# A change to a kernel

A Trainium2 kernel in Tile for eight cores. Each change is traced through the code before it is run; then its result is given, and at the end why.

## The inputs

From the reference program:

~~~python
kernel_name = 'mk_perceiver_d1_seqx_r2_d1a2cd'
~~~

The reference program's inputs, by name, type and shape, before any split over the cores:

~~~text
x: bfloat16 [8, 128, 512]
ctx_1024: bfloat16 [8, 2048, 512]
L0_xattn_Wq: bfloat16 [512, 512]
L0_xattn_Wk: bfloat16 [512, 512]
L0_xattn_Wv: bfloat16 [512, 512]
L0_xattn_Wo: bfloat16 [512, 512]
L0_attn_key: bfloat16 [1024, 2, 512]
L0_attn_value: bfloat16 [1024, 2, 512]
L0_attn_in_w: bfloat16 [1536, 512]
L0_attn_in_b: bfloat16 [1536]
L0_attn_out_w: bfloat16 [512, 512]
L0_attn_out_b: bfloat16 [512]
L0_ffn_router_w: bfloat16 [8, 512]
L0_ffn_w1: bfloat16 [8, 512, 2048]
L0_ffn_w2: bfloat16 [8, 2048, 512]
~~~

## The kernel

This version passes the check below.

~~~python
from concourse import mybir
import concourse.bass as bass
from concourse.masks import make_identity
from concourse.kernels.custom_comms.mesh import (
    tile_mesh_allgather_device,
    tile_mesh_einops_device,
)
G8 = [list(range(8))]
BF = mybir.dt.bfloat16
F32 = mybir.dt.float32
F16 = mybir.dt.float16
I32 = mybir.dt.int32
U32 = mybir.dt.uint32
AF = mybir.ActivationFunctionType
OP = mybir.AluOpType
AX = mybir.AxisListType
CORES = ("core_a", "core_b", "hbm")
RND = 1536.0
EPS = 1e-5
SUM_MAX = 2.0**40
CAP = 321
ISQ = 1.0 / (32.0 ** 0.5)
SLOTS = [(0, 128), (128, 128), (256, 65)]
def input_shard_spec():
    return {
        "x": (CORES, None, None),
        "ctx_1024": (CORES, None, None),
        "L0_ffn_w1": (CORES, None, None),
        "L0_ffn_w2": (CORES, None, None),
    }
PIECES = [(0, 256), (256, 256)]
SUMS = {5: 0, 7: 1, 9: 2, 11: 3, 13: 4, 14: 5}
PLAN = [
    ([], [(2, (0, 1)), (2, (2, 3))], []),
    ([], [(3, (0, 1)), (3, (2, 3))], [0]),
    ([2], [(4, (0, 1))], []),
    ([3], [(6, (0,))], [1, 2]),
    ([4], [(4, (2, 3))], []),
    ([5], [], [3, 4]),
    ([6], [(5, (0, 1))], []),
    ([7], [], [5, 6]),
    ([8], [(5, (2, 3))], []),
    ([9], [(6, (1,))], [7, 8]),
    ([10], [(6, (2, 3))], []),
    ([11], [], [9, 10]),
    ([12], [(7, (0, 1))], []),
    ([], [(7, (2, 3))], [11, 12]),
    ([13, 14], [], []),
    ([15], [], [13, 14]),
]
def layer_norm(nc, sb, x, out, cst, tag, parts=1):
    w = 512 // parts
    st = sb.tile([128, parts, 6], F32, name="ln_st_" + tag)
    mv = sb.tile([128, 2], F32, name="ln_mv_" + tag)
    lv = sb.tile([128, 1], F32, name="ln_lv_" + tag)
    rs = sb.tile([128, 1], F32, name="ln_rs_" + tag)
    for i in range(parts):
        nc.vector.bn_stats(st[:, i, :], x[:, i * w : (i + 1) * w])
    nc.vector.bn_aggr(mv[:], st[:])
    nc.scalar.activation(lv[:], mv[:, 1:2], AF.Ln, bias=cst["eps"][:])
    nc.scalar.activation(rs[:], lv[:], AF.Exp, scale=-0.5)
    nc.vector.tensor_scalar(out=out, in0=x, scalar1=mv[:, 0:1], scalar2=rs[:], op0=OP.subtract, op1=OP.mult)
def all_max(tc, sb, m, cols, tag):
    nc = tc.nc
    n, k = m.shape[1], len(cols)
    ag = sb.tile([128, 8, n], F32, name="gm_ag_" + tag)
    tile_mesh_allgather_device(tc, ag[:], m[:], "R p f -> S p R f", replica_groups=G8)
    mr = sb.tile([128, k], F32, name="gm_mr_" + tag)
    for i, (a, b) in enumerate(cols):
        nc.vector.tensor_reduce(out=mr[:, i : i + 1], in_=ag[:, :, a:b], op=OP.max, axis=AX.XY)
    g = sb.tile([128, k], F32, name="gm_" + tag)
    nc.gpsimd.partition_all_reduce(g[:], mr[:], 128, bass.bass_isa.ReduceOp.max)
    return g, ag
def keep_warm(nc, ps_tile, cst, n):
    for _ in range(n):
        nc.tensor.matmul(ps_tile, lhsT=cst["warm"][:, 0:128], rhs=cst["warm"][:, 0:128], start=True, stop=True, skip_group_check=True)
def constants(nc, cp):
    c = {}
    nc.scalar.preload_act_table_set("natural_log_exp_and_others")
    c["warm"] = cp.tile([128, 512], BF, name="warm")
    nc.vector.memset(c["warm"][:], 0.0)
    c["identf"] = cp.tile([128, 128], F32, name="identf")
    make_identity(nc, c["identf"][:])
    c["eps"] = cp.tile([128, 1], F32, name="eps")
    nc.vector.memset(c["eps"][:], EPS)
    c["rnd"] = cp.tile([128, 1], F32, name="rnd")
    nc.vector.memset(c["rnd"][:], RND)
    c["ones32"] = cp.tile([128, 32], BF, name="ones32")
    nc.vector.memset(c["ones32"][:], 1.0)
    c["ones1"] = cp.tile([1, 128], BF, name="ones1")
    nc.vector.memset(c["ones1"][:], 1.0)
    c["one8"] = cp.tile([128, 8], F32, name="one8")
    nc.vector.memset(c["one8"][:], 1.0)
    c["ident"] = cp.tile([128, 128], BF, name="ident")
    nc.vector.tensor_copy(c["ident"][:], c["identf"][:])
    c["ones128"] = cp.tile([128, 128], F32, name="ones128")
    nc.gpsimd.memset(c["ones128"][:], 1.0)
    c["mask_i"] = cp.tile([128, 128], I32, name="mask_i")
    nc.gpsimd.iota(c["mask_i"][:], pattern=[[-1, 128]], base=128, channel_multiplier=1)
    c["keyrow"] = cp.tile([128, 128], F32, name="keyrow")
    nc.gpsimd.iota(c["keyrow"][:], pattern=[[4, 4], [16, 8], [1, 4]], base=0, channel_multiplier=0, allow_small_or_imprecise_dtypes=True)
    c["slot"] = cp.tile([128, CAP], BF, name="slotiota")
    nc.gpsimd.iota(c["slot"][:], pattern=[[1, CAP]], base=-160, channel_multiplier=0, allow_small_or_imprecise_dtypes=True)
    c["two"] = cp.tile([128, 8], F32, name="two")
    nc.vector.memset(c["two"][:], 3e38)
    c["iota8"] = cp.tile([128, 8], F32, name="iota8")
    nc.gpsimd.iota(c["iota8"][:], pattern=[[1, 8]], base=0, channel_multiplier=0, allow_small_or_imprecise_dtypes=True)
    return c
def late_constants(nc, cp, c):
    mi = c["mask_i"]
    nc.vector.tensor_single_scalar(out=mi[:], in_=mi[:], scalar=3, op=OP.bitwise_and)
    mf = cp.tile([128, 128], F32, name="mask_f")
    nc.vector.tensor_copy(mf[:], mi[:])
    c["mk"] = cp.tile([128, 128], BF, name="mk")
    c["mq"] = cp.tile([128, 128], BF, name="mq")
    nc.vector.memset(c["mk"][:], 0.0)
    nc.vector.memset(c["mq"][:], 0.0)
    nc.vector.tensor_scalar(out=c["mk"][0:4, :], in0=mf[0:4, :], scalar1=0.0, scalar2=None, op0=OP.is_equal)
    nc.vector.tensor_scalar(out=c["mq"][0:4, :], in0=mf[0:4, :], scalar1=0.0, scalar2=1e30, op0=OP.is_equal, op1=OP.mult)
    nc.vector.memset(c["mk"][32:33, :], 1.0)
    nc.vector.memset(c["mq"][32:33, :], -1e30)
    kr = c["keyrow"]
    kd = cp.tile([128, 128], F32, name="keydiag")
    nc.vector.tensor_mul(kd[:], kr[:], c["identf"][:])
    kc = cp.tile([128, 1], F32, name="keycol")
    nc.vector.reduce_sum(kc[:], kd[:], axis=AX.X)
    c["before"] = cp.tile([128, 128], BF, name="before")
    nc.vector.tensor_scalar(out=c["before"][:], in0=kr[:], scalar1=kc[:], scalar2=None, op0=OP.is_gt)
def load_my_weights(nc, ins, t, sb, pid):
    t["wn"] = sb.tile([128, 2, 512], BF, name="wn")
    in_w, out_w = ins["L0_attn_in_w"], ins["L0_attn_out_w"]
    nc.sync.dma_start(out=t["wn"][:, 0, :], in_=in_w[bass.ds(pid * 128, 128), :])
    nc.sync.dma_start(out=t["wn"][0:64, 1, :], in_=in_w[bass.ds(pid * 64 + 1024, 64), :])
    nc.sync.dma_start(out=t["wn"][64:128, 1, :], in_=out_w[bass.ds(pid * 64, 64), :])
def load_inputs(tc, ins, kp, sb, pid):
    nc = tc.nc
    t = {}
    def plain(name, shape, src, pool, eng=nc.sync):
        t[name] = pool.tile(shape, BF, name=name)
        eng.dma_start(out=t[name][:], in_=src)
    def trans(name, src, rows, parts, pool):
        t[name] = pool.tile([128, 4, rows], BF, name=name)
        n = rows // parts
        for i in range(parts):
            nc.sync.dma_start_transpose(out=t[name][:, :, i * n : (i + 1) * n], in_=src[i * n : (i + 1) * n, :])
    ctx = ins["ctx_1024"][0]
    plain("x", [128, 512], ins["x"][0], kp, nc.scalar)
    trans("WkT0", ins["L0_xattn_Wk"][0:256, :], 256, 1, sb)
    trans("ctxT0", ctx[0:256, :], 256, 1, sb)
    trans("WkT1", ins["L0_xattn_Wk"][256:512, :], 256, 1, sb)
    trans("ctxT1", ctx[256:512, :], 256, 1, sb)
    trans("WvT", ins["L0_xattn_Wv"][:, :], 512, 1, sb)
    trans("WqT", ins["L0_xattn_Wq"][:, :], 512, 1, sb)
    for c in range(2, 8):
        trans("ctxT%d" % c, ctx[256 * c : 256 * c + 256, :], 256, 1, sb)
        if c == 3:
            load_my_weights(nc, ins, t, sb, pid)
    trans("WoT", ins["L0_xattn_Wo"][:, :], 512, 1, sb)
    plain("rw", [8, 512], ins["L0_ffn_router_w"][:, :], kp)
    plain("ib", [1, 1536], ins["L0_attn_in_b"][:].unsqueeze(0), kp)
    plain("ob", [1, 512], ins["L0_attn_out_b"][:].unsqueeze(0), kp)
    t["w1"] = kp.tile([128, 4, 2048], BF, name="w1")
    t["w2"] = kp.tile([128, 16, 512], BF, name="w2")
    t["w1_src"] = ins["L0_ffn_w1"][0].rearrange("(k p) f -> p k f", p=128)
    t["w2_src"] = ins["L0_ffn_w2"][0].rearrange("(k p) f -> p k f", p=128)
    return t
def cross_attention(tc, t, kp, sb, ps, cst, x1, ext, safe):
    nc = tc.nc
    W = Weights(tc, t, kp, sb, ps, cst)
    KT = [sb.tile([128, 4, 256], BF, name="KT%d" % c) for c in range(8)]
    V = [sb.tile([128, 512], BF, name="V%d" % i) for i in range(16)]
    QT = sb.tile([128, 4, 128], BF, name="QT")
    O = ps.tile([128, 4, 128], F32, name="O")
    PT, A = {}, {}
    mark = sb.tile([128, 1], F32, name="mark")
    rwT = kp.tile([128, 4, 8], BF, name="rwT")
    xn = sb.tile([128, 512], BF, name="xn")
    layer_norm(nc, sb, t["x"][:], xn[:], cst, "a")
    def k_group(c, gs):
        p = ps.tile([128, 512], F32, name="pk", tag="pj", bufs=2)
        for i, g in enumerate(gs):
            for e in range(4):
                nc.tensor.matmul(p[:, i * 256 : (i + 1) * 256], lhsT=t["WkT%d" % (g // 2)][:, e, g % 2 * 128 : g % 2 * 128 + 128], rhs=t["ctxT%d" % c][:, e, :], start=(e == 0), stop=(e == 3))
        nc.vector.tensor_copy(KT[c][:, gs[0] : gs[-1] + 1, :], p[:, 0 : 256 * len(gs)].rearrange("p (g k) -> p g k", g=len(gs)))
    def v_group(i):
        p = ps.tile([128, 512], F32, name="pv", tag="pj", bufs=2)
        o = (i % 2) * 128
        for e in range(4):
            nc.tensor.matmul(p[:], lhsT=t["ctxT%d" % (i // 2)][:, e, o : o + 128], rhs=t["WvT"][:, e, :], start=(e == 0), stop=(e == 3))
        nc.vector.tensor_copy(V[i][:], p[:])
    def scores(i):
        S = ps.tile([128, 4, 512], F32, name="S", tag="S")
        o = (i % 2) * 128
        for g in range(4):
            for j in range(4):
                r = slice(32 * j, 32 * j + 32)
                nc.tensor.matmul(S[:, j, g * 128 : (g + 1) * 128], lhsT=KT[i // 2][r, g, o : o + 128], rhs=QT[r, g, :], start=True, stop=True)
        P = sb.tile([128, 4, 512], BF, name="P", bufs=6)
        nc.scalar.activation(P[:], S[:], AF.Exp, scale=ISQ)
        PT[i] = P
        if i % 2 and i < 12:
            A[i // 2] = sb.tile([128, 4, 512], BF, name="A", tag="A", bufs=3)
            nc.gpsimd.tensor_tensor(out=A[i // 2][:], in0=PT[i - 1][:], in1=P[:], op=OP.add)
    def router():
        prw = ps.tile([128, 4, 8], BF, name="prw", tag="pj", bufs=2)
        for e in range(4):
            nc.tensor.transpose(prw[:, e, :], t["rw"][:, e * 128 : (e + 1) * 128], cst["ident"][0:8, 0:8])
        nc.vector.tensor_copy(rwT[:], prw[:])
    def row_sum(src, first, last):
        for j in range(4):
            nc.tensor.matmul(den[32 * j : 32 * j + 32, :], lhsT=cst["ones32"][:], rhs=src[:, j, :], start=first, stop=last, skip_group_check=True)
    def av(i):
        P = PT[i]
        for g in range(4):
            for j in range(4):
                h = g * 4 + j
                nc.tensor.matmul(O[32 * j : 32 * j + 32, g, :], lhsT=V[i][:, 32 * h : 32 * h + 32], rhs=P[:, j, g * 128 : (g + 1) * 128],
                                 start=(i == 0 and g == 0), stop=(i == 15), skip_group_check=True)
        if 12 <= i < 15:
            row_sum(P, False, False)
        if i in SUMS:
            row_sum(A[SUMS[i]], i == 5, False)
    wp = ps.tile([128, 512], F32, name="wp", tag="pj", bufs=2)
    for i in range(10):
        nc.tensor.matmul(wp[:], lhsT=cst["warm"][:, 0:128], rhs=cst["warm"][:], start=True, stop=True)
    k_group(0, (0, 1))
    k_group(0, (2, 3))
    pt = ps.tile([128, 4, 128], BF, name="pt_a", tag="pj", bufs=2)
    for e in range(4):
        nc.tensor.transpose(pt[:, e, :], xn[:, e * 128 : (e + 1) * 128], cst["ident"][:])
    xnT = sb.tile([128, 4, 128], BF, name="xnT")
    nc.vector.tensor_copy(xnT[:], pt[:])
    k_group(1, (0, 1))
    k_group(1, (2, 3))
    v_group(0)
    pq = ps.tile([128, 4, 128], F32, name="pq", tag="pj", bufs=2)
    for g in range(4):
        for e in range(4):
            nc.tensor.matmul(pq[:, g, :], lhsT=t["WqT"][:, e, g * 128 : (g + 1) * 128], rhs=xnT[:, e, :], start=(e == 0), stop=(e == 3))
    nc.vector.tensor_copy(QT[:], pq[:])
    v_group(1)
    OT = sb.tile([128, 4, 128], BF, name="OT")
    if safe:
        exact_attention(nc, t, sb, ps, cst, KT, V, QT, O, k_group, v_group, W, router)
        nc.vector.tensor_copy(OT[:], O[:])
        nc.vector.memset(ext[:], 1.0)
    else:
        den = ps.tile([128, 512], F32, name="den")
        for i in range(16):
            if i == 3:
                W.max_send()
            scores(i)
            if i == 7:
                W.max_spread()
            if i == 9:
                W.quantise()
            vs, ks, avs = PLAN[i]
            if i >= 13:
                for c, gs in ks:
                    k_group(c, gs)
            if i == 15:
                for n in vs:
                    v_group(n)
            for n in avs:
                av(n)
            if i < 15:
                for n in vs:
                    v_group(n)
            if i < 13:
                for c, gs in ks:
                    k_group(c, gs)
            if i == 8:
                W.max_receive()
            if i == 10:
                router()
            if i == 11:
                W.finish()
                nc.gpsimd.partition_all_reduce(mark[:], cst["eps"][:], 128, bass.bass_isa.ReduceOp.max)
        row_sum(PT[15], False, True)
        av(15)
        wp = ps.tile([128, 4, 512], F32, name="wp2", tag="S")
        keep_warm(nc, wp[:, 0, 0:128], cst, 30)
        lden = sb.tile([128, 512], F32, name="lden")
        rden = sb.tile([128, 512], F32, name="rden")
        nc.scalar.activation(lden[:], den[:], AF.Ln)
        nc.scalar.activation(rden[:], lden[:], AF.Exp, scale=-1.0)
        nc.vector.tensor_copy(mark[:], lden[:, 0:1])
        nc.vector.tensor_reduce(out=ext[:, 0:1], in_=den[:], op=OP.max, axis=AX.X)
        for k in range(2):
            gs = slice(2 * k, 2 * k + 2)
            nc.vector.tensor_tensor(out=OT[:, gs, :], in0=O[:, gs, :], in1=rden[:, 256 * k : 256 * k + 256].rearrange("p (g q) -> p g q", g=2), op=OP.mult)
        nc.vector.tensor_reduce(out=ext[:, 1:2], in_=den[:], op=OP.min, axis=AX.X)
    po = [ps.tile([128, 256], F32, name="po%d" % k, tag="pj", bufs=2) for k in range(2)]
    for gs in ((0, 1), (2, 3)):
        for k in range(2):
            for g in gs:
                nc.tensor.matmul(po[k][:], lhsT=OT[:, g, :], rhs=t["WoT"][:, g, 256 * k : 256 * k + 256], start=(g == 0), stop=(g == 3))
    if not safe:
        keep_warm(nc, wp[:, 0, 0:128], cst, 14)
    for k in range(2):
        h = slice(256 * k, 256 * k + 256)
        nc.vector.tensor_tensor(out=x1[:, h], in0=po[k][:], in1=t["x"][:, h], op=OP.add)
    return rwT, W
def exact_attention(nc, t, sb, ps, cst, KT, V, QT, O, k_group, v_group, W, router):
    for c in range(2, 8):
        k_group(c, (0, 1))
        k_group(c, (2, 3))
    for i in range(2, 16):
        v_group(i)
    router()
    W.max_send()
    W.max_spread()
    W.max_receive()
    W.quantise()
    W.finish()
    for g in range(4):
        for j in range(4):
            h, r = 4 * g + j, slice(32 * j, 32 * j + 32)
            S = ps.tile([128, 4, 512], F32, name="S_rows", tag="S")
            for c in range(8):
                nc.tensor.matmul(S[:, c // 2, c % 2 * 256 : c % 2 * 256 + 256], lhsT=QT[r, g, :], rhs=KT[c][r, g, :], start=(c % 2 == 0), stop=True, skip_group_check=True)
            mx = sb.tile([128, 1], F32, name="row_max", bufs=2)
            nc.vector.tensor_reduce(out=mx[:], in_=S[:], op=OP.max, axis=AX.XY)
            nm = sb.tile([128, 1], F32, name="row_nmax", bufs=2)
            nc.vector.tensor_scalar(out=nm[:], in0=mx[:], scalar1=-ISQ, scalar2=None, op0=OP.mult)
            P = sb.tile([128, 4, 512], BF, name="P", bufs=6)
            dn = sb.tile([128, 1], F32, name="row_den", bufs=2)
            nc.scalar.activation(P[:], S[:], AF.Exp, bias=nm[:], scale=ISQ, accum_out=dn[:])
            rd = sb.tile([128, 1], F32, name="row_rden", bufs=2)
            nc.vector.reciprocal(rd[:], dn[:])
            Pn = sb.tile([128, 4, 512], BF, name="P_rows", tag="A", bufs=3)
            nc.vector.tensor_scalar(out=Pn[:], in0=P[:], scalar1=rd[:], scalar2=None, op0=OP.mult)
            PT = sb.tile([128, 16, 128], BF, name="PT_rows", bufs=2)
            for a in range(4):
                pt = ps.tile([128, 4, 128], BF, name="pt_rows", tag="pj", bufs=2)
                for b in range(4):
                    nc.tensor.transpose(pt[:, b, :], Pn[:, a, b * 128 : (b + 1) * 128], cst["ident"][:])
                nc.vector.tensor_copy(PT[:, 4 * a : 4 * a + 4, :], pt[:])
            for i in range(16):
                nc.tensor.matmul(O[32 * j : 32 * j + 32, g, :], lhsT=V[i][:, 32 * h : 32 * h + 32], rhs=PT[:, i, :], start=(i == 0 and g == 0), stop=(i == 15), skip_group_check=True)
class Weights:
    def __init__(self, tc, t, kp, sb, ps, cst):
        self.tc, self.t, self.kp, self.sb, self.ps, self.cst = tc, t, kp, sb, ps, cst
        nc = tc.nc
        self.ws = kp.tile([128, 2], F32, name="ws")
        self.wi = kp.tile([128, 2], F32, name="wi")
        self.ws8 = kp.tile([128, 1], F32, name="ws8")
        self.wq = kp.tile([128, 8, 4, 256], BF, name="wq")
        self.brow = kp.tile([1, 1536], BF, name="brow")
    def max_send(self):
        nc, sb, t = self.tc.nc, self.sb, self.t
        wm = sb.tile([128, 2], F32, name="wm")
        for a in range(2):
            nc.vector.tensor_reduce(out=wm[:, a : a + 1], in_=t["wn"][:, a, :], op=OP.max, axis=AX.X, apply_absolute_value=True)
        ag = sb.tile([128, 8, 2], F32, name="wm_ag")
        last = ["WkT0", "WkT1", "WqT", "WvT", "WoT"] + ["ctxT%d" % c for c in range(8)]
        for k, name in enumerate(last):
            nc.gpsimd.tensor_copy(ag[:, k // 2, k % 2 : k % 2 + 1], t[name][:, 3, -1:])
        tile_mesh_allgather_device(self.tc, ag[:], wm[:], "R p f -> S p R f", replica_groups=G8)
        self.ag = ag
    def max_spread(self):
        nc, sb, ag, t = self.tc.nc, self.sb, self.ag, self.t
        mr = sb.tile([128, 2], F32, name="wm_mr")
        nc.vector.tensor_reduce(out=mr[:], in_=ag[:].rearrange("p r f -> p f r"), op=OP.max, axis=AX.X)
        dg = sb.tile([128, 2, 128], F32, name="wm_dg")
        for a in range(2):
            nc.scalar.activation(dg[:, a, :], self.cst["identf"][:], AF.Identity, scale=mr[:, a : a + 1])
        self.dg = dg
        for w in ("w1", "w2"):
            nc.scalar.copy(t[w][:, 0, 0:2], mr[:])
            nc.sync.dma_start(out=t[w][:], in_=t[w + "_src"])
    def max_receive(self):
        nc, sb, dg = self.tc.nc, self.sb, self.dg
        pb = self.ps.tile([128, 256], F32, name="wm_pb", tag="pj", bufs=2)
        nc.tensor.matmul(pb[:], lhsT=self.cst["ones128"][:], rhs=dg[:].rearrange("p a q -> p (a q)"), start=True, stop=True)
        mx = sb.tile([128, 2], F32, name="wm_mx")
        nc.vector.tensor_reduce(out=mx[:, 0:1], in_=pb[:, 0:192], op=OP.max, axis=AX.X)
        nc.vector.tensor_reduce(out=mx[:, 1:2], in_=pb[:, 192:256], op=OP.max, axis=AX.X)
        nc.vector.tensor_scalar(out=self.ws[:], in0=mx[:], scalar1=1.0 / 127.0, scalar2=1e-8, op0=OP.mult, op1=OP.max)
        nc.vector.reciprocal(self.wi[:], self.ws[:])
        nc.vector.tensor_scalar(out=self.ws8[:], in0=self.ws[:, 0:1], scalar1=1e8, scalar2=None, op0=OP.mult)
    def quantise(self):
        nc, sb, t = self.tc.nc, self.sb, self.t
        pt = self.ps.tile([128, 4, 2, 128], BF, name="wq_pt", tag="pj", bufs=2)
        for a in range(2):
            for e in range(4):
                nc.tensor.transpose(pt[:, e, a, :], t["wn"][:, a, e * 128 : (e + 1) * 128], self.cst["ident"][:])
        h = sb.tile([128, 4, 256], F16, name="wq_h")
        pv = pt[:].rearrange("p e a i -> p e (a i)")
        for a, b, k in ((0, 192, 0), (192, 256, 1)):
            nc.vector.tensor_scalar(out=h[:, :, a:b], in0=pv[:, :, a:b], scalar1=self.wi[:, k : k + 1], scalar2=RND, op0=OP.mult, op1=OP.add)
        self.mine = sb.tile([128, 1024], BF, name="wq_mine")
        nc.vector.tensor_scalar(out=self.mine[:], in0=h[:].rearrange("p e i -> p (e i)"), scalar1=RND + 127.0, scalar2=RND, op0=OP.min, op1=OP.subtract)
        nc.gpsimd.tensor_scalar(out=self.brow[:], in0=t["ib"][:], scalar1=self.wi[0:1, 0:1], scalar2=None, op0=OP.mult)
    def finish(self):
        tile_mesh_allgather_device(self.tc, self.wq[:].rearrange("p r e i -> p r (e i)"), self.mine[:], "R p f -> S p R f", replica_groups=G8)
    def block(self, w, e, g):
        return self.wq[:, 4 * w + g, e, 0:128]
    def whole(self, w, e):
        return self.wq[:, :, e, 64 * w : 64 * w + 64]
def self_attention(tc, t, W, sb, ps, cst, y1, x2, ext, flag):
    nc = tc.nc
    ws, ws8, brow = W.ws, W.ws8, W.brow
    def tiny(name, dt=F32, n=1):
        return sb.tile([128, n], dt, name=name)
    wt = ps.tile([128, 2, 512], F32, name="wt", tag="SH0")
    k1 = ps.tile([128, 2, 512], F32, name="k1", tag="SH1")
    warm = lambda n: keep_warm(nc, wt[:, 0, 0:128], cst, n)
    m1 = tiny("m1", n=5)
    PX = [ps.tile([128, 512], F32, name="px%d" % w, tag="px%d" % w) for w in range(3)]
    halves = [PX[1][:, 0:256], k1[:, 0, 0:256]]
    block = lambda w, g: PX[0][:, g * 128 : g * 128 + 128] if w == 0 else halves[g // 2][:, g % 2 * 128 : g % 2 * 128 + 128]
    warm(8)
    nc.tensor.matmul(PX[2][:], lhsT=cst["ones1"][:], rhs=brow[:, 1024:1536], start=True, stop=False)
    for w in range(2):
        for g in range(4):
            f0 = w * 512 + g * 128
            nc.tensor.matmul(block(w, g), lhsT=brow[:, f0 : f0 + 128], rhs=cst["ones1"][:], start=(g == 0 or 2 * w == g), stop=False, skip_group_check=True)
    warm(4)
    xn = sb.tile([128, 512], BF, name="xn2")
    layer_norm(nc, sb, y1[:], xn[:], cst, "b")
    pt = ps.tile([128, 4, 128], BF, name="pt_b", tag="tiny")
    for e in range(4):
        nc.tensor.transpose(pt[:, e, :], xn[:, e * 128 : (e + 1) * 128], cst["ident"][:])
    warm(6)
    xnT = sb.tile([128, 4, 128], BF, name="xnT2")
    nc.vector.tensor_copy(xnT[:], pt[:])
    nc.vector.reciprocal(ext[:, 1:2], ext[:, 1:2])
    good = tiny("good")
    nc.vector.tensor_scalar(out=good[:], in0=ext[:, 0:1], scalar1=ext[:, 1:2], scalar2=SUM_MAX, op0=OP.max, op1=OP.is_le)
    nc.vector.tensor_scalar(out=m1[:, 4:5], in0=good[:], scalar1=-1.0, scalar2=1.0, op0=OP.mult, op1=OP.add)
    for e in range(4):
        nc.tensor.matmul(PX[2][:], lhsT=xnT[:, e, :], rhs=W.whole(2, e), start=False, stop=(e == 3))
    nc.vector.tensor_reduce(out=m1[:, 3:4], in_=PX[2][:], op=OP.max, axis=AX.X, apply_absolute_value=True)
    for w in range(2):
        for g in range(4):
            for e in range(4):
                nc.tensor.matmul(block(w, g), lhsT=W.block(w, e, g), rhs=xnT[:, e, :], start=False, stop=(e == 3), skip_group_check=True)
            if w == 1 and g % 2:
                nc.vector.tensor_reduce(out=m1[:, 1 + g // 2 : 2 + g // 2], in_=halves[g // 2], op=OP.max, axis=AX.X, apply_absolute_value=True)
        if w == 0:
            nc.vector.tensor_reduce(out=m1[:, 0:1], in_=PX[0][:], op=OP.max, axis=AX.X, apply_absolute_value=True)
    warm(20)
    gm1, ag1 = all_max(tc, sb, m1, [(0, 4), (0, 1)], "1")
    g1, g1q = gm1[:, 0:1], gm1[:, 1:2]
    warm(36)
    rg = tiny("rg")
    nc.vector.reciprocal(rg[:], g1)
    r = tiny("r")
    nc.vector.tensor_scalar(out=r[:], in0=rg[:], scalar1=127.0, scalar2=ws8[:], op0=OP.mult, op1=OP.min)
    X16 = [sb.tile([128, 512], F16, name="X16_%d" % w) for w in range(3)]
    XI = [sb.tile([128, 512], BF, name="XI%d" % w) for w in range(3)]
    for src, w, h in ((PX[0][:], 0, slice(0, 512)), (halves[0], 1, slice(0, 256)), (halves[1], 1, slice(256, 512)), (PX[2][:], 2, slice(0, 512))):
        nc.scalar.activation(X16[w][:, h], src, AF.Identity, bias=cst["rnd"][:], scale=r[:])
    mq = tiny("mq", F16)
    nc.vector.tensor_scalar(out=mq[:], in0=g1q, scalar1=r[:], scalar2=RND, op0=OP.mult, op1=OP.add)
    sxa = tiny("sxa")
    nc.vector.tensor_scalar(out=sxa[:], in0=g1, scalar1=ws[:, 0:1], scalar2=1.0 / 127.0, op0=OP.mult, op1=OP.mult)
    mqi = tiny("mqi")
    nc.vector.tensor_scalar(out=mqi[:], in0=mq[:], scalar1=-RND, scalar2=None, op0=OP.add)
    sx = tiny("sx")
    nc.vector.tensor_scalar(out=sx[:], in0=sxa[:], scalar1=1e-8, scalar2=None, op0=OP.max)
    rq = tiny("rq")
    nc.vector.reciprocal(rq[:], mqi[:])
    sxq = tiny("sxq")
    nc.vector.tensor_scalar(out=sxq[:], in0=sx[:], scalar1=ISQ * 1e8, scalar2=None, op0=OP.mult)
    rat = tiny("rat")
    nc.vector.tensor_scalar(out=rat[:], in0=rq[:], scalar1=127.0, scalar2=sxq[:], op0=OP.mult, op1=OP.min)
    def whole_number(w):
        nc.vector.tensor_scalar(out=XI[w][:], in0=X16[w][:], scalar1=RND + 127.0, scalar2=RND, op0=OP.min, op1=OP.subtract)
    whole_number(0)
    q16 = sb.tile([128, 512], F16, name="q16")
    nc.vector.tensor_scalar(out=q16[:], in0=XI[0][:], scalar1=rat[:], scalar2=RND, op0=OP.mult, op1=OP.add)
    sqa = tiny("sqa")
    nc.vector.tensor_scalar(out=sqa[:], in0=mqi[:], scalar1=sx[:], scalar2=ISQ / 127.0, op0=OP.mult, op1=OP.mult)
    QI = sb.tile([128, 512], BF, name="QI")
    nc.vector.tensor_scalar(out=QI[:], in0=q16[:], scalar1=RND + 127.0, scalar2=RND, op0=OP.min, op1=OP.subtract)
    whole_number(1)
    sq = tiny("sq")
    nc.vector.tensor_scalar(out=sq[:], in0=sqa[:], scalar1=1e-8, scalar2=None, op0=OP.max)
    sx8 = tiny("sx8")
    nc.vector.tensor_scalar(out=sx8[:], in0=sx[:], scalar1=1e8, scalar2=None, op0=OP.mult)
    ssc = tiny("ssc")
    nc.vector.tensor_scalar(out=ssc[:], in0=sq[:], scalar1=sx[:], scalar2=None, op0=OP.mult)
    whole_number(2)
    if flag is not None:
        fl, bad = tiny("fl"), tiny("bad")
        nc.vector.tensor_reduce(out=fl[:], in_=ag1[:, :, 4:5], op=OP.max, axis=AX.XY)
        nc.gpsimd.partition_all_reduce(bad[:], fl[:], 128, bass.bass_isa.ReduceOp.max)
    S = [ps.tile([128, 2, 512], F32, name="S2_%d" % k, tag="SH%d" % k) for k in range(2)]
    for j in range(4):
        nc.tensor.matmul(S[j // 2][:, j % 2, 0:128], lhsT=cst["mk"][:], rhs=cst["mq"][:], start=True, stop=False, skip_group_check=True)
    for g in range(4):
        for j in range(4):
            rr = slice(32 * j, 32 * j + 32)
            for c in range(4):
                q = slice(g * 128 + 32 * c, g * 128 + 32 * c + 32)
                nc.tensor.matmul(S[j // 2][32 * c : 32 * c + 32, j % 2, 32 * g : 32 * g + 32], lhsT=QI[rr, q], rhs=XI[1][rr, q], start=False, stop=True,
                                 tile_position=(32 * j, 32 * c), skip_group_check=True)
    SM = sb.tile([128, 16, 32], F32, name="SM")
    mxr = tiny("mxr", n=16)
    E = sb.tile([128, 16, 32], BF, name="E")
    sm = tiny("sm", n=16)
    rsm = tiny("rsm", n=16)
    Pn = sb.tile([128, 16, 32], BF, name="Pn")
    PTq = sb.tile([128, 512], BF, name="PTq")
    for hf in range(2):
        hs = slice(8 * hf, 8 * hf + 8)
        Sv = S[hf][:, :, 0:128].rearrange("p j (g k) -> p j g k", g=4)
        nc.vector.tensor_reduce(out=mxr[:, hs].rearrange("p (j g) -> p j g", j=2), in_=Sv, op=OP.max, axis=AX.X)
        nc.vector.tensor_tensor(out=SM[:, hs, :].rearrange("p (j g) k -> p j g k", j=2), in0=Sv,
                                in1=mxr[:, hs].rearrange("p (j g) -> p j g", j=2).unsqueeze(3).to_broadcast([128, 2, 4, 32]), op=OP.subtract)
        nc.scalar.activation(E[:, hs, :], SM[:, hs, :], AF.Exp, scale=ssc[:])
    keep_warm(nc, PX[0][:, 0:128], cst, 50)
    hh = [slice(0, 8), slice(8, 16)]
    for hf, eng in enumerate((nc.vector, nc.vector)):
        nc.vector.reduce_sum(sm[:, hh[hf]], E[:, hh[hf], :], axis=AX.X)
        nc.vector.reciprocal(rsm[:, hh[hf]], sm[:, hh[hf]])
        eng.scalar_tensor_tensor(out=Pn[:, hh[hf], :], in0=E[:, hh[hf], :], scalar=1.0, in1=rsm[:, hh[hf]].unsqueeze(2).to_broadcast([128, 8, 32]), op0=OP.mult, op1=OP.mult)
    for hf in range(2):
        nc.vector.transpose(PTq[:, 256 * hf : 256 * hf + 256], Pn[:, hh[hf], :].rearrange("p h k -> p (h k)"))
    H = [ps.tile([128, 2, 512], F32, name="H2_%d" % k, tag="SH%d" % k) for k in range(2)]
    m2 = tiny("m2", n=2)
    for k in range(2):
        for j in range(4):
            for g in range(4):
                for c in (2 * k, 2 * k + 1):
                    rr = slice(32 * c, 32 * c + 32)
                    h = g * 4 + j
                    o = (j * 4 + g) * 32
                    nc.tensor.matmul(H[k][32 * j : 32 * j + 32, c % 2, 32 * g : 32 * g + 32], lhsT=XI[2][rr, 32 * h : 32 * h + 32], rhs=PTq[rr, o : o + 32], start=True, stop=True,
                                     tile_position=(32 * c, 32 * j), skip_group_check=True)
        nc.vector.tensor_reduce(out=m2[:, k : k + 1], in_=H[k][:, :, 0:128], op=OP.max, axis=AX.XY, apply_absolute_value=True)
    keep_warm(nc, PX[0][:, 0:128], cst, 18)
    g2, _ = all_max(tc, sb, m2, [(0, 2)], "2")
    keep_warm(nc, PX[0][:, 0:128], cst, 24)
    rg2 = tiny("rg2")
    nc.vector.reciprocal(rg2[:], g2[:])
    rh = tiny("rh")
    nc.vector.tensor_scalar(out=rh[:], in0=rg2[:], scalar1=127.0, scalar2=sx8[:], op0=OP.mult, op1=OP.min)
    sh = tiny("sh")
    nc.vector.tensor_scalar(out=sh[:], in0=g2[:], scalar1=sx[:], scalar2=1.0 / 127.0, op0=OP.mult, op1=OP.mult)
    h16 = [sb.tile([128, 2, 4, 32], F16, name="h16_%d" % k) for k in range(2)]
    Hq = [H[k][:, :, 0:128].rearrange("p c (g q) -> p c g q", g=4) for k in range(2)]
    nc.scalar.activation(h16[1][:], Hq[1], AF.Identity, bias=cst["rnd"][:], scale=rh[:])
    nc.vector.tensor_scalar(out=h16[0][:], in0=Hq[0], scalar1=rh[:], scalar2=RND, op0=OP.mult, op1=OP.add)
    so = tiny("so")
    nc.vector.tensor_scalar(out=so[:], in0=sh[:], scalar1=1e-8, scalar2=ws[:, 1:2], op0=OP.max, op1=OP.mult)
    HI = sb.tile([128, 4, 128], BF, name="HI")
    HIv = HI[:].rearrange("p g (c q) -> p g c q", c=4)
    def whole_heads(k):
        nc.vector.tensor_scalar(out=HIv[:, :, 2 * k : 2 * k + 2], in0=h16[k][:].rearrange("p c g q -> p g c q"), scalar1=RND + 127.0, scalar2=RND, op0=OP.min, op1=OP.subtract)
    whole_heads(0)
    rso = tiny("rso")
    nc.vector.reciprocal(rso[:], so[:])
    whole_heads(1)
    orow = sb.tile([1, 512], BF, name="orow")
    nc.scalar.activation(orow[:], t["ob"][:], AF.Identity, scale=rso[0:1, :])
    so8 = tiny("so8")
    nc.vector.tensor_scalar(out=so8[:], in0=so[:], scalar1=1e8, scalar2=None, op0=OP.mult)
    if flag is not None:
        nc.vector.tensor_copy(flag[:], bad[0:1, :])
    py = [ps.tile([128, 256], F32, name="py%d" % i, tag=("px0", "px2")[i]) for i in range(2)]
    m3 = tiny("m3", n=2)
    for i in range(2):
        cs = slice(4 * i, 4 * i + 4)
        for g in range(4):
            nc.tensor.matmul(py[i][:], lhsT=HI[:, g, :], rhs=W.whole(3, g)[:, cs, :], start=(g == 0), stop=False)
    for i in range(2):
        nc.tensor.matmul(py[i][:], lhsT=cst["ones1"][:], rhs=orow[:, 256 * i : 256 * i + 256], start=False, stop=True)
        nc.vector.tensor_reduce(out=m3[:, i : i + 1], in_=py[i][:], op=OP.max, axis=AX.X, apply_absolute_value=True)
    keep_warm(nc, PX[1][:, 0:128], cst, 18)
    g3, _ = all_max(tc, sb, m3, [(0, 2)], "3")
    keep_warm(nc, PX[1][:, 0:128], cst, 60)
    rg3 = tiny("rg3")
    nc.vector.reciprocal(rg3[:], g3[:])
    ry = tiny("ry")
    nc.vector.tensor_scalar(out=ry[:], in0=rg3[:], scalar1=127.0, scalar2=so8[:], op0=OP.mult, op1=OP.min)
    sya = tiny("sya")
    nc.vector.tensor_scalar(out=sya[:], in0=g3[:], scalar1=so[:], scalar2=1.0 / 127.0, op0=OP.mult, op1=OP.mult)
    y16 = sb.tile([128, 512], F16, name="y16")
    YI = sb.tile([128, 512], BF, name="YI")
    a, b = slice(0, 256), slice(256, 512)
    nc.scalar.activation(y16[:, b], py[1][:], AF.Identity, bias=cst["rnd"][:], scale=ry[:])
    nc.vector.tensor_scalar(out=y16[:, a], in0=py[0][:], scalar1=ry[:], scalar2=RND, op0=OP.mult, op1=OP.add)
    sy = tiny("sy")
    nc.vector.tensor_scalar(out=sy[:], in0=sya[:], scalar1=1e-8, scalar2=None, op0=OP.max)
    for h in (a, b):
        nc.vector.tensor_scalar(out=YI[:, h], in0=y16[:, h], scalar1=RND + 127.0, scalar2=RND, op0=OP.min, op1=OP.subtract)
    for h, eng in ((a, nc.vector), (b, nc.vector)):
        eng.scalar_tensor_tensor(out=x2[:, h], in0=YI[:, h], scalar=sy[:], in1=y1[:, h], op0=OP.mult, op1=OP.add)
def route(tc, sb, ps, cst, xc, rs, rwT):
    nc = tc.nc
    pl = ps.tile([128, 8], F32, name="pl", tag="tiny", bufs=1)
    xcT = [sb.tile([128, 2, 128], BF, name="xcT%d" % k) for k in range(2)]
    for k in range(2):
        pt = ps.tile([128, 2, 128], BF, name="pt_c", tag="m", bufs=4)
        for e in range(2):
            nc.tensor.transpose(pt[:, e, :], xc[k][:, e * 128 : (e + 1) * 128], cst["ident"][:])
        nc.vector.tensor_copy(xcT[k][:], pt[:])
    for e in range(4):
        nc.tensor.matmul(pl[:], lhsT=xcT[e // 2][:, e % 2, :], rhs=rwT[:, e, :], start=(e == 0), stop=(e == 3))
    top = sb.tile([128, 8], F32, name="top")
    nc.vector.max(top[:], pl[:])
    two = cst["two"]
    nc.vector.tensor_copy(two[:, 0:2], top[:, 0:2])
    rest = sb.tile([128, 8], F32, name="rest")
    nc.vector.match_replace(out=rest[:], in_to_replace=two[:], in_values=pl[:], imm_value=-3e38)
    M = sb.tile([128, 8, 1], BF, name="M")
    nc.vector.tensor_tensor(out=M[:, :, 0], in0=rest[:], in1=pl[:], op=OP.not_equal)
    nl1 = sb.tile([128, 1], F32, name="nl1")
    nc.vector.tensor_scalar(out=nl1[:], in0=top[:, 0:1], scalar1=rs[:], scalar2=-1.0, op0=OP.mult, op1=OP.mult)
    e2 = sb.tile([128, 1], F32, name="e2")
    nc.scalar.activation(e2[:], top[:, 1:2], AF.Exp, bias=nl1[:], scale=rs[:])
    sw = sb.tile([128, 1], F32, name="sw")
    nc.scalar.activation(sw[:], e2[:], AF.Silu)
    tix = sb.tile([128, 8], U32, name="tix")
    nc.vector.max_index(tix[:], top[:], pl[:])
    return M, (tix, e2)
def gates(nc, sb, cst, tix, e2):
    tif = sb.tile([128, 2], F32, name="tif")
    nc.vector.tensor_copy(tif[:], tix[:, 0:2])
    o0 = sb.tile([128, 8], F32, name="o0")
    nc.vector.tensor_scalar(out=o0[:], in0=cst["iota8"][:], scalar1=tif[:, 0:1], scalar2=None, op0=OP.is_equal)
    o1 = sb.tile([128, 8], F32, name="o1")
    nc.vector.tensor_scalar(out=o1[:], in0=cst["iota8"][:], scalar1=tif[:, 1:2], scalar2=None, op0=OP.is_equal)
    dn = sb.tile([128, 1], F32, name="dn")
    nc.vector.tensor_scalar(out=dn[:], in0=e2[:], scalar1=1.0, scalar2=None, op0=OP.add)
    g0 = sb.tile([128, 1], F32, name="g0")
    nc.vector.reciprocal(g0[:], dn[:])
    o2 = sb.tile([128, 8], F32, name="o2")
    nc.vector.scalar_tensor_tensor(out=o2[:], in0=o1[:], scalar=e2[:], in1=o0[:], op0=OP.mult, op1=OP.add)
    G = sb.tile([128, 8], F32, name="G")
    nc.vector.tensor_scalar(out=G[:], in0=o2[:], scalar1=g0[:], scalar2=None, op0=OP.mult)
    return G
def experts(tc, t, sb, ps, cst, rwT, x2, outs):
    nc = tc.nc
    st = sb.tile([128, 2, 6], F32, name="ln_st_c")
    mv = sb.tile([128, 2], F32, name="ln_mv_c")
    for i in range(2):
        nc.vector.bn_stats(st[:, i, :], x2[:, 256 * i : 256 * i + 256])
    nc.vector.bn_aggr(mv[:], st[:])
    xc = [sb.tile([128, 256], BF, name="xc%d" % k) for k in range(2)]
    for k in range(2):
        nc.vector.tensor_scalar(out=xc[k][:], in0=x2[:, 256 * k : 256 * k + 256], scalar1=mv[:, 0:1], scalar2=None, op0=OP.subtract)
    lv = sb.tile([128, 1], F32, name="ln_lv_c")
    rs = sb.tile([128, 1], F32, name="ln_rs_c")
    nc.scalar.activation(lv[:], mv[:, 1:2], AF.Ln, bias=cst["eps"][:])
    nc.scalar.activation(rs[:], lv[:], AF.Exp, scale=-0.5)
    nm = sb.tile([128, 1], F32, name="ln_nm_c")
    nc.vector.tensor_scalar(out=nm[:], in0=mv[:, 0:1], scalar1=rs[:], scalar2=-1.0, op0=OP.mult, op1=OP.mult)
    xf = sb.tile([128, 512], BF, name="xf")
    XP = [(0, 128), (128, 128), (256, 256)]
    for a, w in XP[:1] + [(128, 384)]:
        nc.scalar.activation(xf[:, a : a + w], x2[:, a : a + w], AF.Identity, bias=nm[:], scale=rs[:])
    XA = [sb.tile([128, 8, w], BF, name="XA%d" % h) for h, (a, w) in enumerate(XP)]
    def send_tokens(h, stream):
        a, w = XP[h]
        tile_mesh_allgather_device(tc, XA[h][:], xf[:, a : a + w], "R p f -> S p R f", replica_groups=G8, stream=stream)
    send_tokens(0, "b")
    M, chosen = route(tc, sb, ps, cst, xc, rs, rwT)
    wt = ps.tile([128, 128], F32, name="wt3", tag="dt", bufs=2)
    keep_warm(nc, wt[:], cst, 24)
    MR = sb.tile([128, 8, 1], BF, name="MR")
    tile_mesh_einops_device(tc, MR[:], M[:], rearrange="R p S f -> S p R f", replica_groups=G8)
    send_tokens(1, "c")
    send_tokens(2, "b")
    pr = ps.tile([128, 1], F32, name="pr", tag="tiny", bufs=1)
    for r in range(8):
        nc.tensor.matmul(pr[:], lhsT=cst["before"][:], rhs=MR[:, r, :], start=(r == 0), stop=(r == 7))
    keep_warm(nc, wt[:], cst, 12)
    incl = sb.tile([128, 8], F32, name="incl")
    nc.vector.tensor_tensor_scan(incl[:], cst["one8"][:], MR[:, :, 0], 0.0, op0=OP.mult, op1=OP.add)
    off = sb.tile([128, 8], F32, name="off")
    nc.vector.tensor_scalar(out=off[:], in0=MR[:, :, 0], scalar1=-4097.0, scalar2=4096.0 - 160.0, op0=OP.mult, op1=OP.add)
    sl = sb.tile([128, 8], F32, name="sl")
    nc.vector.scalar_tensor_tensor(out=sl[:], in0=off[:], scalar=pr[:], in1=incl[:], op0=OP.add, op1=OP.add)
    D = [sb.tile([128, CAP], BF, name="D%d" % r) for r in range(8)]
    for r in range(8):
        nc.vector.tensor_scalar(out=D[r][:], in0=cst["slot"][:], scalar1=sl[:, r : r + 1], scalar2=None, op0=OP.is_equal)
    SO = sb.tile([128, 8], F32, name="SO")
    tile_mesh_einops_device(tc, SO[:].unsqueeze(2), sl[:].unsqueeze(2), rearrange="R p S f -> S p R f", replica_groups=G8)
    res = sb.tile([128, 512], F32, name="res")
    nc.vector.tensor_tensor(out=res[:], in0=x2[:], in1=xf[:], op=OP.add)
    resq = sb.tile([128, 512], F32, name="resq")
    for c in range(4):
        for l in range(8):
            (nc.sync, nc.scalar)[l % 2].dma_start(out=resq[l * 16 + c * 4 : l * 16 + c * 4 + 4, :], in_=res[c * 32 + l * 4 : c * 32 + l * 4 + 4, :])
    G = gates(nc, sb, cst, *chosen)
    bufT = [sb.tile([128, CAP], BF, name="bufT%d" % e) for e in range(4)]
    pd = [ps.tile([128, CAP], F32, name="pd%d" % e, tag="m", bufs=4) for e in range(4)]
    for r in range(8):
        for e in range(2):
            nc.tensor.matmul(pd[e][:], lhsT=XA[e][:, r, :], rhs=D[r][:], start=(r == 0), stop=(r == 7))
    for e in range(2):
        for r in range(8):
            nc.tensor.matmul(pd[2 + e][:], lhsT=XA[2][:, r, e * 128 : e * 128 + 128], rhs=D[r][:], start=(r == 0), stop=(r == 7))
    for e in range(4):
        (nc.vector.tensor_copy if e % 2 else nc.scalar.copy)(bufT[e][:], pd[e][:])
    hT = [sb.tile([128, CAP], BF, name="hT%d" % f) for f in range(16)]
    Dg = [sb.tile([128, CAP], BF, name="Dg%d" % r) for r in range(8)]
    for r in range(8):
        nc.vector.tensor_scalar(out=Dg[r][:], in0=cst["slot"][:], scalar1=SO[:, r : r + 1], scalar2=G[:, r : r + 1], op0=OP.is_equal, op1=OP.mult)
    DT = sb.tile([128, 3, 1024], BF, name="DT")
    ph = {}
    def hidden(f, es):
        if 0 in es:
            ph[f] = ps.tile([128, CAP], F32, name="ph", tag="m", bufs=4)
        for e in es:
            nc.tensor.matmul(ph[f][:], lhsT=t["w1"][:, e, f * 128 : (f + 1) * 128], rhs=bufT[e][:], start=(e == 0), stop=(e == 3))
        if 3 in es:
            nc.scalar.activation(hT[f][:], ph.pop(f)[:], AF.Silu)
    hidden(0, range(3))
    hidden(1, range(3))
    hidden(0, [3])
    hidden(1, [3])
    for f in range(2, 16):
        hidden(f, range(4))
        if f in (9, 11, 13):
            s = (f - 9) // 2
            o, n = SLOTS[s]
            pdt = ps.tile([128, 1024], BF, name="pdt", tag="dt", bufs=2)
            for r in range(8):
                nc.tensor.transpose(pdt[0:n, r * 128 : (r + 1) * 128], Dg[r][:, o : o + n], cst["ident"][:])
            for r in range(8):
                cols = slice(r * 128, r * 128 + 128)
                nc.vector.tensor_copy(DT[0:n, s, cols].rearrange("p (l c b) -> p c l b", l=8, c=4), pdt[0:n, cols].rearrange("p (c l b) -> p c l b", c=4, l=8))
    ov = outs[0].rearrange("l (c b r) d -> (l c b) r d", c=4, b=4)
    og, oh, oa, ob = ([None, None] for _ in range(4))
    def second(i, s):
        a, w = PIECES[i]
        o, n = SLOTS[s]
        p2 = ps.tile([128, w], F32, name="p2", tag="m", bufs=4)
        for f in range(16):
            nc.tensor.matmul(p2[0:n, :], lhsT=hT[f][:, o : o + n], rhs=t["w2"][:, f, a : a + w], start=(f == 0), stop=(f == 15))
        nc.vector.tensor_copy(og[i][:, s, :] if s < 2 else oh[i][:], p2[0:n, :])
    def send_most(i):
        tile_mesh_allgather_device(tc, oa[i][:].rearrange("p r s f -> p r (s f)"), og[i][:].rearrange("p s f -> p (s f)"), "R p f -> S p R f", replica_groups=G8)
    def send_rest(i):
        tile_mesh_allgather_device(tc, ob[i][:], oh[i][:], "R p f -> S p R f", replica_groups=G8, stream="b")
    def combine(k):
        i, a = k // 2, k % 2 * 128
        pc = ps.tile([128, 128], F32, name="pc", tag="dt", bufs=2)
        for s, (o, n) in enumerate(SLOTS):
            for r in range(8):
                rhs = oa[i][:, r, s, a : a + 128] if s < 2 else ob[i][:, r, a : a + 128]
                nc.tensor.matmul(pc[:], lhsT=DT[0:n, s, r * 128 : (r + 1) * 128], rhs=rhs, start=(s == 0 and r == 0), stop=(s == 2 and r == 7))
        nc.vector.tensor_tensor(out=fin[k][:], in0=pc[:], in1=resq[:, k * 128 : k * 128 + 128], op=OP.add)
    def send_final(k):
        tile_mesh_allgather_device(tc, FA[k][:], fin[k][:], "R p f -> S p R f", replica_groups=G8, stream="c")
        (nc.sync, nc.scalar)[k % 2].dma_start(out=ov[:, :, k * 128 : k * 128 + 128], in_=FA[k][:])
    fin = [sb.tile([128, 128], BF, name="fin%d" % k) for k in range(4)]
    FA = [sb.tile([128, 8, 128], BF, name="FA%d" % k) for k in range(4)]
    for i, (a, w) in enumerate(PIECES):
        og[i] = sb.tile([128, 2, w], BF, name="og%d" % i)
        oh[i] = sb.tile([65, w], BF, name="oh%d" % i)
        oa[i] = sb.tile([128, 8, 2, w], BF, name="oa%d" % i)
        ob[i] = sb.tile([65, 8, w], BF, name="ob%d" % i)
    second(0, 0)
    second(0, 1)
    send_most(0)
    second(0, 2)
    send_rest(0)
    second(1, 0)
    second(1, 1)
    send_most(1)
    combine(0)
    send_final(0)
    second(1, 2)
    send_rest(1)
    for k in range(1, 4):
        combine(k)
        send_final(k)
def run(tc, ins, outs, flag):
    nc = tc.nc
    pid = nc.sync.partition_id()
    ET = mybir.EngineType
    by_hand = lambda: tc.manual_schedule(engines={ET.PE, ET.DVE, ET.Activation, ET.Pool})
    with tc.sbuf_pool(name="const", bufs=1) as cp, tc.sbuf_pool(name="keep", bufs=1) as kp:
        x1 = kp.tile([128, 512], BF, name="x1")
        ext = kp.tile([128, 2], F32, name="ext")
        with tc.sbuf_pool(name="s1", bufs=1) as sb:
            t = load_inputs(tc, ins, kp, sb, pid)
            with tc.psum_pool(name="ps1", bufs=1, reuse_waits="tile") as ps, by_hand():
                cst = constants(nc, cp)
                late_constants(nc, cp, cst)
                rwT, W = cross_attention(tc, t, kp, sb, ps, cst, x1, ext, flag is None)
        with tc.sbuf_pool(name="s2", bufs=1, reuse_waits="tile") as sb:
            y1 = sb.tile([128, 512], BF, name="y1")
            tile_mesh_einops_device(tc, y1[:], x1[:], rearrange="R (c b S) f -> S (c R b) f", sizes={"c": 4, "b": 4}, replica_groups=G8)
            x2 = sb.tile([128, 512], F32, name="x2")
            with tc.psum_pool(name="ps2", bufs=1, reuse_waits="tile") as ps:
                with by_hand():
                    self_attention(tc, t, W, sb, ps, cst, y1, x2, ext, flag)
            with tc.psum_pool(name="ps3", bufs=1, reuse_waits="tile") as ps:
                with tc.manual_schedule(engines={ET.PE, ET.Pool, ET.DVE}):
                    experts(tc, t, sb, ps, cst, rwT, x2, outs)
def kernel(tc, ins, outs):
    nc = tc.nc
    with tc.sbuf_pool(name="guard", bufs=1) as gp:
        flag = gp.tile([1, 1], I32, name="flag")
        run(tc, ins, outs, flag)
        redo = nc.values_load(flag[0:1, 0:1], min_val=0, max_val=128)
    with tc.If(redo > 0):
        run(tc, ins, outs, None)
~~~

## The check

Each version is built for the chip and then run in the instruction-level simulator with its race detector on. The run must end, and the outputs must be finite and agree with the reference within bounds. A version can fail by a data race, a semaphore race, a deadlock, NaN or inf, wrong values, a read of memory that it has not written, or a refusal by the build. The simulator fills memory that was never written with NaN and refuses most reads of bytes that still belong to an earlier tile. Tile gives a tile its slot at its first write; tiles of one tag take their slots in the order in which the code first writes them, while other ready work may be reordered; a deadlock over slots is found when the kernel is built.

## Change 1, to the kernel above

~~~diff
--- before.py
+++ after.py
@@ -103,6 +103,8 @@
     nc.gpsimd.iota(c["slot"][:], pattern=[[1, CAP]], base=-160, channel_multiplier=0, allow_small_or_imprecise_dtypes=True)
     c["two"] = cp.tile([128, 8], F32, name="two")
     nc.vector.memset(c["two"][:], 3e38)
+    c["rowi"] = cp.tile([128, 128], F32, name="rowi")
+    nc.gpsimd.iota(c["rowi"][:], pattern=[[1, 128]], base=0, channel_multiplier=0, allow_small_or_imprecise_dtypes=True)
     c["iota8"] = cp.tile([128, 8], F32, name="iota8")
     nc.gpsimd.iota(c["iota8"][:], pattern=[[1, 8]], base=0, channel_multiplier=0, allow_small_or_imprecise_dtypes=True)
     return c
@@ -124,6 +126,10 @@
     nc.vector.tensor_mul(kd[:], kr[:], c["identf"][:])
     kc = cp.tile([128, 1], F32, name="keycol")
     nc.vector.reduce_sum(kc[:], kd[:], axis=AX.X)
+    c["perm"] = cp.tile([128, 128], F32, name="perm")
+    nc.vector.tensor_scalar(out=c["perm"][:], in0=c["rowi"][:], scalar1=kc[:], scalar2=None, op0=OP.is_equal)
+    c["permb"] = cp.tile([128, 128], BF, name="permb")
+    nc.vector.tensor_copy(c["permb"][:], c["perm"][:])
     c["before"] = cp.tile([128, 128], BF, name="before")
     nc.vector.tensor_scalar(out=c["before"][:], in0=kr[:], scalar1=kc[:], scalar2=None, op0=OP.is_gt)
 def load_my_weights(nc, ins, t, sb, pid):
@@ -660,7 +666,10 @@
     send_tokens(0, "b")
     M, chosen = route(tc, sb, ps, cst, xc, rs, rwT)
     wt = ps.tile([128, 128], F32, name="wt3", tag="dt", bufs=2)
-    keep_warm(nc, wt[:], cst, 24)
+    prq = ps.tile([128, 512], F32, name="prq")
+    nc.tensor.matmul(prq[:], lhsT=cst["perm"][:], rhs=x2[:], start=True, stop=False)
+    nc.tensor.matmul(prq[:], lhsT=cst["permb"][:], rhs=xf[:], start=False, stop=True)
+    keep_warm(nc, wt[:], cst, 10)
     MR = sb.tile([128, 8, 1], BF, name="MR")
     tile_mesh_einops_device(tc, MR[:], M[:], rearrange="R p S f -> S p R f", replica_groups=G8)
     send_tokens(1, "c")
@@ -680,12 +689,8 @@
         nc.vector.tensor_scalar(out=D[r][:], in0=cst["slot"][:], scalar1=sl[:, r : r + 1], scalar2=None, op0=OP.is_equal)
     SO = sb.tile([128, 8], F32, name="SO")
     tile_mesh_einops_device(tc, SO[:].unsqueeze(2), sl[:].unsqueeze(2), rearrange="R p S f -> S p R f", replica_groups=G8)
-    res = sb.tile([128, 512], F32, name="res")
-    nc.vector.tensor_tensor(out=res[:], in0=x2[:], in1=xf[:], op=OP.add)
     resq = sb.tile([128, 512], F32, name="resq")
-    for c in range(4):
-        for l in range(8):
-            (nc.sync, nc.scalar)[l % 2].dma_start(out=resq[l * 16 + c * 4 : l * 16 + c * 4 + 4, :], in_=res[c * 32 + l * 4 : c * 32 + l * 4 + 4, :])
+    nc.vector.tensor_copy(resq[:], prq[:])
     G = gates(nc, sb, cst, *chosen)
     bufT = [sb.tile([128, CAP], BF, name="bufT%d" % e) for e in range(4)]
     pd = [ps.tile([128, CAP], F32, name="pd%d" % e, tag="m", bufs=4) for e in range(4)]
@@ -747,10 +752,14 @@
                 nc.tensor.matmul(pc[:], lhsT=DT[0:n, s, r * 128 : (r + 1) * 128], rhs=rhs, start=(s == 0 and r == 0), stop=(s == 2 and r == 7))
         nc.vector.tensor_tensor(out=fin[k][:], in0=pc[:], in1=resq[:, k * 128 : k * 128 + 128], op=OP.add)
     def send_final(k):
-        tile_mesh_allgather_device(tc, FA[k][:], fin[k][:], "R p f -> S p R f", replica_groups=G8, stream="c")
-        (nc.sync, nc.scalar)[k % 2].dma_start(out=ov[:, :, k * 128 : k * 128 + 128], in_=FA[k][:])
+        i, a = k // 2, k % 2 * 128
+        tile_mesh_allgather_device(tc, FA[i][:, :, a : a + 128], fin[k][:], "R p f -> S p R f", replica_groups=G8, stream="c")
+        if k % 2:
+            for h, eng in enumerate((nc.sync, nc.scalar)):
+                rows = slice(64 * h, 64 * h + 64)
+                eng.dma_start(out=ov[rows, :, i * 256 : i * 256 + 256], in_=FA[i][rows])
     fin = [sb.tile([128, 128], BF, name="fin%d" % k) for k in range(4)]
-    FA = [sb.tile([128, 8, 128], BF, name="FA%d" % k) for k in range(4)]
+    FA = [sb.tile([128, 8, 256], BF, name="FA%d" % i) for i in range(2)]
     for i, (a, w) in enumerate(PIECES):
         og[i] = sb.tile([128, 2, w], BF, name="og%d" % i)
         oh[i] = sb.tile([65, w], BF, name="oh%d" % i)
~~~

### Trace

1. The diff, hunk by hunk.
 - `constants`: new `rowi`, [128,128] F32, Pool iota 0..127 along the free dimension.
 - `late_constants`: new `perm` (F32, 512 B) from `rowi` and `kc`, then `permb` (BF, 256 B).
 - `experts`, after `route`: new PSUM tile `prq`, [128,512] F32, two matmuls into it; the warm count falls from 24 to 10.
 - `experts`, later: `res` and its 32 DMAs go; `resq` is copied from `prq` on Vector.
 - `send_final`: the gather lands in half of `FA[i]`; after odd `k`, two DMAs of 64 rows each write `ov`.
 - `FA`: four tiles [128,8,128] become two [128,8,256].

2. `rowi`: is it written before it is read? The iota has `pattern=[[1, 128]]`, base 0, channel multiplier 0, so every partition holds 0, 1, ..., 127, exact in F32. `constants` runs before `late_constants`, and the iota's only output is this tile. Its Pool neighbours are the iotas of `slot` and `iota8`, neither touching its bytes. The Vector read depends on a Pool write, which Tile orders by semaphore. No Pool constant waits on `perm`, so no cycle forms.

3. `perm`: is it the right permutation, or its inverse? `keyrow` has pattern `[[4, 4], [16, 8], [1, 4]]`, so at index 32c+4l+b it holds 4c+16l+b. `kd` keeps the diagonal and `kc` is its row sum, so kc[p] = 16l+4c+b for p = 32c+4l+b. Then perm[k,m] = 1 where m = kc[k]. The Trainium skill states that a matmul computes `lhsT.T @ rhs`, so prq[m] = sum over k of perm[k,m]·x2[k], which places source row k at row kc[k]. The removed DMAs sent row c*32+l*4+b to l*16+c*4+b.
 - First: k = 0 goes to 0 in both forms.
 - Middle: k = 37 (c=1, l=1, b=1) goes to 16+4+1 = 21 in both.
 - Last: k = 127 (c=3, l=7, b=3) goes to 112+12+3 = 127 in both.
 The direction is correct.

4. The two matmuls. The first has F32 operands on both sides (`perm`, `x2`), the second BF on both (`permb`, `xf`). All are in SBUF, contraction 128, 512 output columns. Output is 512 × 4 = 2048 bytes, exactly one bank. The skill limits one matmul to one bank and a moving operand to 128×512 for all dtypes, so the shapes are legal. An F32 pair also appears in `max_receive` with `ones128` and `dg`, but here the width is 512; the stated limit covers it.
 Does the group accumulate properly? `start=True` on the first clears the bank's bits and writes; the second has `start=False` and adds, with `stop=True`. No other matmul targets that bank between them. PSUM accumulates fp32, so `prq` holds the permuted x2 plus the permuted xf, which was `resq`. Zeros and ones are exact in BF.

5. Are `x2` and `xf` complete when PE reads them? `x2` is written by the two halves of the last `scalar_tensor_tensor`, earlier on Vector. `xf` is written by activations over columns 0:128 and 128:512, both before this point in code. The reads depend on all of those, and Tile makes the waits. Neither tile is written again, so no late overwrite meets these reads. The second matmul may stand waiting for neither PE nor Vector work placed behind it: the inputs of `xf` are `x2`, `nm` and `rs`.

6. PSUM in `ps3`: does the new bank fit? Tag `tiny` takes 1, `m` takes 4, `dt` takes 2, `prq` takes 1: 8 banks in all. `pdt` is 1024 × 2 = 2048 bytes, one bank; `CAP` 321 × 4 = 1284 bytes pads to one. The skill gives 8 banks, so the pool is exactly full. `ps2` likewise uses 2+2+3+1 = 8, so the bank of `prq` earlier held an attention tile; its release is tracked by the pool's reuse waits. Those readers produce `x2` or precede it, so waiting on them cannot close a cycle.

7. `nc.vector.tensor_copy(resq[:], prq[:])`: Vector may read PSUM, one input, F32 to F32 in SBUF. It depends on both matmuls. On PE these stand before the `pr` matmuls that wait for `MR`; on Vector the copy stands after the `sl` and `D` work, which itself needs `pr`. Hence the copy waits on something already earlier in PE order. No deadlock. `prq` is not rewritten, no other tile of `ps3` shares its bank, and the copy depends on both matmuls, so there is no bank conflict in `ps3`.

8. Removing `res`: which waits leave with it? The Vector add waited on `xf`, and the DMAs ordered `resq` before `combine`. Now `combine` reads `resq` after a Vector copy, in the same tile with a tracked dependency. `gates` uses only `chosen` and the constant `iota8`. The loss is harmless.

9. `send_final`, by hand. k=0: i=0, a=0, gather into FA[0][:,:,0:128]. k=1: i=0, a=128, gather into columns 128:256, then output. k=2: FA[1], a=0. k=3: FA[1], a=128, then output. Could the output DMA read unfilled bytes? At k=1 and k=3 both halves have a gather written in code before it, and the DMA reads the whole row range, hence depends on both. All 128 rows are covered by 0:64 and 64:128.
 Destination: `ov[rows, :, i*256 : i*256+256]` is [64,8,256], matching `FA[i][rows]`. The columns tile 0:256 and 256:512, so the four DMAs are disjoint. The row merge is uniform: step 8·512 = 4096 elements, and l steps 128·512 = 16·4096.

10. Does the gather accept a destination whose rank step is 256 while the run is 128? The helper's body is left out. For each rank the block is one contiguous 128-element run per partition, so partition and free steps remain legal. If the two gathers into one tile were treated as overlapping, that would only order the second after the first; both are on stream "c" in the same order on every core, so no circular wait shows.

11. Space. Constants grow by 512+512+256 = 1280 bytes; `res` gives back 2048 in `s2`; `FA` stays at 8192 bytes. The `s1` phase, the largest, sums roughly to 190 KiB against about 208 KiB usable, well clear.

12. Weighing. The riskiest new access is the gather into a strided half of `FA[i]`, followed by the joint output read; it closes on `if k % 2:` standing after both gathers in the code. The next is the eighth bank, which fits exactly. The permutation agrees with the removed copies at every index tried. The forecast is a pass, with residual doubt over the unseen gather helper.

Verdict before the run: it passes the check (chance of passing: 84 in 100).

### Result

The version passed the check.

## Why change 1 passed

A near version read memory that it had not written, or went out of bounds:

~~~text
concourse.bass_interp.WorkerFailure: Worker process crashed during simulation: 1 (exit code 1), 2 (exit code 1), 3 (exit code 1), 4 (exit code 1), 5 (exit code 1), 6 (exit code 1), 8 (exit code 1)
Worker 1 raised ValueError: res_2084: access pattern [[2048, 8], [1, 2048]] at element offset 0, with 4-byte elements, spans bytes [0, 8192) of each partition, counted from the tensor's first byte there, but the tensor's bytes there are [0, 2048). On trn2 a run past the end does not wrap into the next partition: it lands on whatever is allocated after the tensor in the same one. Keep the access inside the tensor, or allocate one tensor that covers the whole range
[cut]
~~~

From that version to this one (the hunks that bear on the fault; one other is left out):

~~~diff
--- before.py
+++ after.py
@@ -125,4 +127,8 @@
     kc = cp.tile([128, 1], F32, name="keycol")
     nc.vector.reduce_sum(kc[:], kd[:], axis=AX.X)
+    c["perm"] = cp.tile([128, 128], F32, name="perm")
+    nc.vector.tensor_scalar(out=c["perm"][:], in0=c["rowi"][:], scalar1=kc[:], scalar2=None, op0=OP.is_equal)
+    c["permb"] = cp.tile([128, 128], BF, name="permb")
+    nc.vector.tensor_copy(c["permb"][:], c["perm"][:])
     c["before"] = cp.tile([128, 128], BF, name="before")
     nc.vector.tensor_scalar(out=c["before"][:], in0=kr[:], scalar1=kc[:], scalar2=None, op0=OP.is_gt)
@@ -661,5 +667,8 @@
     M, chosen = route(tc, sb, ps, cst, xc, rs, rwT)
     wt = ps.tile([128, 128], F32, name="wt3", tag="dt", bufs=2)
-    keep_warm(nc, wt[:], cst, 24)
+    prq = ps.tile([128, 512], F32, name="prq")
+    nc.tensor.matmul(prq[:], lhsT=cst["perm"][:], rhs=x2[:], start=True, stop=False)
+    nc.tensor.matmul(prq[:], lhsT=cst["permb"][:], rhs=xf[:], start=False, stop=True)
+    keep_warm(nc, wt[:], cst, 10)
     MR = sb.tile([128, 8, 1], BF, name="MR")
     tile_mesh_einops_device(tc, MR[:], M[:], rearrange="R p S f -> S p R f", replica_groups=G8)
@@ -681,10 +690,6 @@
     SO = sb.tile([128, 8], F32, name="SO")
     tile_mesh_einops_device(tc, SO[:].unsqueeze(2), sl[:].unsqueeze(2), rearrange="R p S f -> S p R f", replica_groups=G8)
-    res = sb.tile([128, 512], F32, name="res")
-    nc.vector.tensor_tensor(out=res[:], in0=x2[:], in1=xf[:], op=OP.add)
     resq = sb.tile([128, 512], F32, name="resq")
-    rv = resq[:].rearrange("(l c b) f -> c l b f", l=8, c=4)
-    for c in range(4):
-        nc.sync.dma_start(out=rv[c], in_=res[c * 32 : c * 32 + 32, :].rearrange("(l b) f -> l b f", l=8))
+    nc.vector.tensor_copy(resq[:], prq[:])
     G = gates(nc, sb, cst, *chosen)
     bufT = [sb.tile([128, CAP], BF, name="bufT%d" % e) for e in range(4)]
~~~

The risky place is the row permutation of `x2` + `xf` across partitions. The near version did it with one DMA per `c`, `in_=res[c * 32 : c * 32 + 32, :].rearrange("(l b) f -> l b f", l=8)` into `rv[c]`. There `b` steps whole partitions in a later dimension. The message shows `[[2048, 8], [1, 2048]]`: `b` and `f` merged to 2048 elements, 8192 bytes, against the 2048 bytes that `res` has in a partition. The deciding rule is in the message and in the Trainium skill's DMA page: the partition comes from dim 0 only, and a run past the row lands on what is allocated after it. The message names only the `res` side; the `rv[c]` destination has the same shape, so the same fault there is likely.

This version has no such pattern. `nc.tensor.matmul(prq[:], lhsT=cst["perm"][:], rhs=x2[:], start=True, stop=False)` and its `permb` partner move rows through the contraction, and `nc.vector.tensor_copy(resq[:], prq[:])` is a plain partition-by-partition copy. `perm` has its ones at column `kc[k]` = 16l+4c+b for row 32c+4l+b, the order wanted. In the kernel before change 1, four-row slices kept partitions in dim 0.

On a chip. No chip run of this version is shown, and a pass in the simulator leaves that open.

The trace in hindsight. The forecast was right. Step 3 decided it, with steps 4 and 7: the permutation matches the removed copies (37 goes to 16+4+1 = 21), the accumulation is one group, and the copy follows both matmuls. One false figure: step 11 says "sums roughly to 190 KiB"; the printed tiles of the first run's `s1` phase with `const` and `keep` add up to about 181 KiB, which leaves the fit unchanged. The bank count of 8 in step 6 and the strides 4096 and 65536 = 16·4096 in step 9 recount correctly. Step 10 rested on the left-out gather helper; the pass settles in the simulator that its write to half of `FA[i]` is accepted. Step 12 ranked that gather above the permutation, where the near version in fact broke.

To carry over. When a change moves rows between SBUF partitions, check that every SBUF-side DMA pattern steps partitions in dim 0 only; where a matmul replaces it, check which index of the 0/1 matrix is contracted and that the PSUM tile fits the free banks.
